# A change to a kernel

A Trainium2 kernel in Tile for eight cores. Each change is traced through the code before it is run; then its result is given, and at the end why.

## The inputs

From the reference program:

~~~python
kernel_name = 'mk_seq_postln_d1_jaxref_r4_49c945'
_drawn_inputs = setup_float32
def setup_float32(seed: int=0):
    np.random.seed(seed)
    _w = jnp.asarray
    def _L0_attn_setup():
        import jax, jax.numpy as jnp
        import numpy as np
        DIM_MODEL = 512
        DQK = 64
        DV = 64
        NUM_HEADS = 32
        NUM_GROUPS = 8
        H_PER_G = NUM_HEADS // NUM_GROUPS
        ROPE_THETA = 10000.0
        RMS_EPS = 1e-06
        def _rope(x):
            d = x.shape[-1]
            s = x.shape[-2]
            inv_freq = 1.0 / ROPE_THETA ** (jnp.arange(0, d, 2, dtype=jnp.float32) / d)
            ang = jnp.arange(s, dtype=jnp.float32)[:, None] * inv_freq[None, :]
            cos, sin = (jnp.cos(ang), jnp.sin(ang))
            x1, x2 = (x[..., :d // 2], x[..., d // 2:])
            return jnp.concatenate([x1 * cos - x2 * sin, x2 * cos + x1 * sin], axis=-1)
        key = jax.random.key(0)
        k1, k2, k3 = jax.random.split(key, 3)
        b, s = (2, 512)
        concat = NUM_HEADS * DQK + NUM_GROUPS * (DQK + DV)
        x = jax.random.normal(k1, (b, s, DIM_MODEL), dtype=jnp.float32)
        w_in = jax.random.normal(k2, (concat, DIM_MODEL), dtype=jnp.float32) * DIM_MODEL ** (-0.5)
        w_out = jax.random.normal(k3, (DIM_MODEL, NUM_HEADS * DV), dtype=jnp.float32) * (NUM_HEADS * DV) ** (-0.5)
        rms_w = jnp.ones((DIM_MODEL,), dtype=jnp.float32)
        return {'x': x, 'w_in': w_in, 'w_out': w_out, 'rms_w': rms_w}
    _L0_attn_in = _L0_attn_setup()
    def _L0_ffn_setup():
        import jax, jax.numpy as jnp
        import numpy as np
        def ternary_quantize(t, threshold, scale):
            return jnp.where(t > threshold, scale, jnp.where(t < -threshold, -scale, 0.0)).astype(t.dtype)
        key = jax.random.key(0)
        k1, k2, k3 = jax.random.split(key, 3)
        B, S, D = (4, 1024, 512)
        x = jax.random.normal(k1, (B, S, D), dtype=jnp.float32)
        weight = jax.random.normal(k2, (D, D), dtype=jnp.float32) * 0.02
        rram_variation = jax.random.normal(k3, (D, D), dtype=jnp.float32) * 0.05
        return {'x': x, 'weight': weight, 'rram_variation': rram_variation}
    _L0_ffn_in = _L0_ffn_setup()
    _d = {'L0_attn_x': _L0_attn_in['x'], 'L0_attn_w_in': _L0_attn_in['w_in'], 'L0_attn_w_out': _L0_attn_in['w_out'], 'L0_attn_rms_w': _L0_attn_in['rms_w'], 'L0_ffn_weight': _L0_ffn_in['weight'], 'L0_ffn_rram_variation': _L0_ffn_in['rram_variation']}
    _x0 = _d['L0_attn_x']
    _d['L0_attn_x'] = jax.random.normal(jax.random.fold_in(jax.random.key(0), 1), (2, 1024, 512), dtype=_x0.dtype)
    del _x0
    return _d
def setup_float32(seed=0):
    import zlib
    import numpy as np
    out = dict(_drawn_inputs(seed))
    spreads = {'L0_attn_rms_w': (1.0, 0.2)}
    factors = {}
    for name, (base, spread) in spreads.items():
        noise = np.random.default_rng([zlib.crc32(name.encode()), seed]).standard_normal(out[name].shape)
        drawn = base * np.exp(spread * noise) if base else spread * noise
        out[name] = jnp.asarray(drawn.astype(out[name].dtype))
    for name, factor in factors.items():
        out[name] = (out[name] * factor).astype(out[name].dtype)
    return out
def setup_inputs():
    return {k: jnp.asarray(v).astype(jnp.bfloat16) for k, v in setup_float32(0).items()}
~~~

## The kernel

This version passes the check below.

~~~python
import numpy as np
import ml_dtypes
from concourse import mybir, bass
from concourse.libnrt import (PhysicalAddress, get_dma_mask_from_physical, logical_to_physical_core_id)
ET = mybir.EngineType
AF = mybir.ActivationFunctionType
OP = mybir.AluOpType
BF = mybir.dt.bfloat16
F32 = mybir.dt.float32
bf16 = ml_dtypes.bfloat16
def input_shard_spec():
    return {
        "L0_attn_x": ("core_a", None, None),
        "L0_attn_w_out": (None, ("core_b", "hbm")),
    }
def _peer(arm, r):
    lg = arm.logical - arm.logical % 8 + r
    ph = logical_to_physical_core_id(lg, arm.node_id_4, trn_type="TRN2")
    pa = PhysicalAddress.from_phys(ph, node_id=arm.node_id_4)
    return pa, get_dma_mask_from_physical(int(arm) % 128, ph)
def _pick(mask, lo, n):
    e = [k for k in range(16) if mask >> k & 1]
    return sum(1 << k for k in e[lo:lo + n])
def _tables():
    d, s = 64, 1024
    inv = 1.0 / 10000.0 ** (np.arange(0, d, 2, dtype=np.float32) / d)
    ang = np.arange(s, dtype=np.float32)[:, None] * inv[None, :].astype(np.float32)
    cos, sin = np.cos(ang).T, np.sin(ang).T
    c = np.concatenate([cos] * 4, 0)
    sn = np.concatenate([-sin, sin, -sin, sin], 0)
    ident = np.eye(128, dtype=np.float32)
    rot = np.zeros((128, 128), np.float32)
    for m in range(128):
        rot[m ^ 32, m] = 1.0
    pair = 0.5 * (np.arange(128)[:, None] % 64 == np.arange(128)[None, :] % 64)
    return c.astype(bf16), sn.astype(bf16), np.concatenate([ident, rot, 2 * ident], 1).astype(bf16), pair.astype(np.float32)
def kernel(tc, ins, outs):
    nc = tc.nc
    x, w_in, w_out = ins["L0_attn_x"], ins["L0_attn_w_in"], ins["L0_attn_w_out"]
    rms_w, fw, fv = ins["L0_attn_rms_w"], ins["L0_ffn_weight"], ins["L0_ffn_rram_variation"]
    out = outs[0]
    tcos, tsin, tmat, tpair = _tables()
    dcos = nc.inline_tensor(tcos, name="tcos")
    dsin = nc.inline_tensor(tsin, name="tsin")
    dmat = nc.inline_tensor(tmat, name="tmat")
    dpair = nc.inline_tensor(tpair, name="tpair")
    def mm(o, l, r, start, stop):
        nc.tensor.matmul(o, lhsT=l, rhs=r, start=start, stop=stop, skip_group_check=True)
    with (
        tc.tile_pool(name="const", bufs=1) as cp,
        tc.tile_pool(name="work", bufs=2) as wp,
        tc.tile_pool(name="psS", bufs=2, space=bass.MemoryType.PSUM) as psS,
        tc.tile_pool(name="psO", bufs=2, space=bass.MemoryType.PSUM) as psO,
        tc.tile_pool(name="psM", bufs=2, space=bass.MemoryType.PSUM) as psM,
        tc.manual_schedule(),
    ):
        xT = cp.tile([128, 4, 1024], BF, name="xT")
        wraw = cp.tile([128, 4, 768], BF, name="wraw")
        rw = cp.tile([128, 4], BF, name="rw")
        mats = cp.tile([128, 384], BF, name="mats")
        ident, rotm, ident2 = mats[:, 0:128], mats[:, 128:256], mats[:, 256:384]
        cosT = cp.tile([128, 1024], BF, name="cosT")
        sinT = cp.tile([128, 1024], BF, name="sinT")
        nc.sync.dma_start_transpose(out=xT[:, :, 0:256], in_=x[0, 0:256, :])
        sq4 = nc.sync.partition_id() % 4
        nc.sync.dma_start_transpose(out=wraw[:, :, 512:640], in_=w_in[bass.ds(sq4 * 128 + 2048, 128), :])
        nc.sync.dma_start_transpose(out=wraw[:, :, 0:512], in_=w_in[bass.ds(sq4 * 512, 512), :])
        nc.sync.dma_start_transpose(out=wraw[:, :, 640:768], in_=w_in[bass.ds(sq4 * 128 + 2560, 128), :])
        nc.scalar.dma_start(out=rw[:], in_=rms_w[:].rearrange("(k p) -> p k", p=128))
        nc.scalar.dma_start(out=cosT[:, 0:256], in_=dcos[:, 0:256])
        nc.scalar.dma_start(out=sinT[:, 0:256], in_=dsin[:, 0:256])
        nc.scalar.dma_start(out=mats[:], in_=dmat[:, :])
        nc.scalar.preload_act_table_set("natural_log_exp_and_others")
        for b in range(1, 4):
            nc.sync.dma_start_transpose(out=xT[:, :, b * 256:(b + 1) * 256], in_=x[0, b * 256:(b + 1) * 256, :])
        nc.sync.dma_start(out=cosT[:, 256:1024], in_=dcos[:, 256:1024])
        nc.sync.dma_start(out=sinT[:, 256:1024], in_=dsin[:, 256:1024])
        woT = cp.tile([128, 4, 512], BF, name="woT")
        fT = cp.tile([128, 4, 512], BF, name="fT")
        vT = cp.tile([128, 4, 512], BF, name="vT")
        nc.sync.dma_start_transpose(out=woT[:], in_=w_out[:, :])
        nc.sync.dma_start_transpose(out=fT[:], in_=fw[:, :])
        nc.sync.dma_start_transpose(out=vT[:], in_=fv[:, :])
        pair = cp.tile([128, 128], F32, name="pair")
        nc.sync.dma_start(out=pair[:], in_=dpair[:, :])
        xres = [cp.tile([128, 512 if e == 0 else 256], BF, name=f"xres{e}") for e in range(3)]
        nc.sync.dma_start(out=xres[0][:], in_=x[0, bass.ds(sq4 * 128, 128), :])
        for e in (1, 2):
            for o in range(2):
                nc.sync.dma_start(out=xres[e][64 * o:64 * o + 64, :],
                                  in_=x[0, bass.ds(sq4 * 64 + 256 + 256 * e, 64), o * 256:(o + 1) * 256])
        eps5 = cp.tile([128, 1], F32, name="eps5")
        eps6 = cp.tile([128, 1], F32, name="eps6")
        nc.vector.memset(eps5[:], 1e-5)
        nc.vector.memset(eps6[:], 1e-6)
        ln33 = cp.tile([128, 1], F32, name="ln33")
        nc.vector.memset(ln33[:], float(np.log(0.33)))
        ones = cp.tile([128, 128], BF, name="ones")
        nc.vector.memset(ones[:], 1.0)
        v1 = cp.tile([128, 8, 2, 65], BF, name="v1")
        nc.vector.memset(v1[:, :, :, 64:65], 1.0)
        rcv = [cp.tile([128, 4, 512 if e == 0 else 256], BF, name=f"rcv{e}") for e in range(3)]
        g = [cp.tile([128, 8 if e == 0 else 4, 512], BF, name=f"g{e}") for e in range(3)]
        for e in range(3):
            nc.gpsimd.memset(g[e][:], 0.0)
        wT = cp.tile([128, 4, 768], BF, name="wT")
        qk = cp.tile([128, 5, 1024], BF, name="qk")
        ob = cp.tile([128, 8, 512], BF, name="ob")
        oT = cp.tile([128, 4, 1024], BF, name="oT")
        wfT = cp.tile([128, 4, 512], BF, name="wfT")
        def scale_w(part):
            for k in range(4):
                if part == "q":
                    o = wT[:, k, 0:512].rearrange("p (h g d) -> p g h d", h=4, g=2)
                    i = wraw[:, k, 0:512].rearrange("p (g h d) -> p g h d", h=4, g=2)
                else:
                    c = 512 if part == "k" else 640
                    o, i = wT[:, k, c:c + 128], wraw[:, k, c:c + 128]
                nc.vector.tensor_scalar(out=o, in0=i, scalar1=rw[:, k:k + 1], scalar2=None, op0=OP.mult)
        rb, cs, s4s, qss = {}, {}, {}, {}
        def prep0(b):
            bs = slice(b * 256, (b + 1) * 256)
            sq = wp.tile([128, 4, 256], BF, name="sq")
            nc.scalar.activation(out=sq[:], in_=xT[:, :, bs], func=AF.Square)
            s2 = wp.tile([128, 2, 256], BF, name="s2")
            nc.vector.tensor_tensor(out=s2[:], in0=sq[:, 0:2, :], in1=sq[:, 2:4, :], op=OP.add)
            s4 = wp.tile([128, 256], BF, name="s4")
            nc.vector.tensor_tensor(out=s4[:], in0=s2[:, 0, :], in1=s2[:, 1, :], op=OP.add)
            s4s[b] = s4
        def prep1(b):
            bs = slice(b * 256, (b + 1) * 256)
            s4 = s4s.pop(b)
            ps = psM.tile([128, 258], F32, name="pss", tag="M")
            mm(ps[:, 0:256], ones[:], s4[:], True, True)
            for j in range(2):
                mm(ps[:, 256 + j:257 + j], s4[:, j * 128:(j + 1) * 128], ones[:, 0:1], True, True)
            lr = wp.tile([128, 258], F32, name="lr")
            nc.scalar.activation(out=lr[:], in_=ps[:], func=AF.Ln, scale=1.0 / 512, bias=eps6[:])
            r = wp.tile([128, 258], F32, name="rb")
            nc.scalar.activation(out=r[:], in_=lr[:], func=AF.Exp, scale=-0.5)
            c = wp.tile([128, 2, 256], BF, name="cs")
            nc.vector.tensor_tensor(out=c[:, 0, :], in0=cosT[:, bs], in1=r[:, 0:256], op=OP.mult)
            nc.vector.tensor_tensor(out=c[:, 1, :], in0=sinT[:, bs], in1=r[:, 0:256], op=OP.mult)
            rb[b], cs[b] = r, c
        def feats(f):
            return slice(512, 640) if f == 0 else slice((f - 1) * 128, f * 128)
        def proj(b, f0, n):
            bs = slice(b * 256, (b + 1) * 256)
            ps = psM.tile([128, 512], F32, name="ps", tag="M")
            for j in range(n):
                for k in range(4):
                    mm(ps[:, j * 256:(j + 1) * 256], wT[:, k, feats(f0 + j)], xT[:, k, bs], k == 0, k == 3)
            if n == 1:
                for j in range(2):
                    for k in range(4):
                        mm(ps[:, 256 + j * 128:384 + j * 128], xT[:, k, b * 256 + j * 128:b * 256 + (j + 1) * 128],
                           wT[:, k, 640:768], k == 0, k == 3)
            m = n * 256
            qs = wp.tile([128, 512], BF, name="qs", bufs=3)
            nc.scalar.copy(out=qs[:, 0:m], in_=ps[:, 0:m])
            if n == 1:
                for j in range(2):
                    nc.vector.tensor_scalar(out=v1[:, 2 * b + j, :, 0:64],
                                            in0=ps[:, 256 + j * 128:384 + j * 128].rearrange("p (g d) -> p g d", g=2),
                                            scalar1=rb[b][:, 256 + j:257 + j], scalar2=None, op0=OP.mult)
            qss[b, f0] = qs
        def rope(b, f0, n):
            bs = slice(b * 256, (b + 1) * 256)
            m = n * 256
            qs = qss.pop((b, f0))
            pr = psM.tile([128, 512], F32, name="pr", tag="M")
            mm(pr[:, 0:m], rotm, qs[:, 0:m], True, True)
            c = cs[b]
            cb = c[:, 0, :].unsqueeze(1).to_broadcast([128, n, 256])
            sb = c[:, 1, :].unsqueeze(1).to_broadcast([128, n, 256])
            t1 = wp.tile([128, 2, 256], BF, name="t1")
            nc.vector.tensor_tensor(out=t1[:, 0:n], in0=qs[:, 0:m].rearrange("p (j t) -> p j t", j=n), in1=cb, op=OP.mult)
            t2 = wp.tile([128, 2, 256], BF, name="t2")
            nc.vector.tensor_tensor(out=t2[:, 0:n], in0=pr[:, 0:m].rearrange("p (j t) -> p j t", j=n), in1=sb, op=OP.mult)
            nc.vector.tensor_tensor(out=qk[:, f0:f0 + n, bs], in0=t1[:, 0:n], in1=t2[:, 0:n], op=OP.add)
        def block(b):
            return [lambda: proj(b, 0, 2), lambda: proj(b, 2, 2), lambda: rope(b, 0, 2), lambda: proj(b, 4, 1),
                    lambda: rope(b, 2, 2), lambda: rope(b, 4, 1)]
        def ffn_weights(a):
            t = wp.tile([128, 512], BF, name="ft")
            nc.vector.tensor_scalar(out=t[:], in0=fT[:, a, :], scalar1=0.2, scalar2=None, op0=OP.is_gt)
            u = wp.tile([128, 512], BF, name="fu")
            nc.vector.scalar_tensor_tensor(out=u[:], in0=fT[:, a, :], scalar=-0.2, in1=t[:], op0=OP.is_lt, op1=OP.subtract)
            t3 = wp.tile([128, 512], BF, name="ft3")
            nc.vector.tensor_scalar(out=t3[:], in0=vT[:, a, :], scalar1=-0.5, scalar2=None, op0=OP.mult)
            nc.vector.scalar_tensor_tensor(out=wfT[:, a, :], in0=u[:], scalar=0.3, in1=t3[:], op0=OP.mult, op1=OP.add)
        its = [(c, h, i) for c in range(4) for h in range(4) for i in range(c + 1)]
        P, po = {}, {}
        def qk_it(n):
            c, h, i = its[n]
            diag = i == 0
            pair = c if diag else i - 1
            s = psS.tile([128, 2, 512], F32, name="s", tag="S")
            for sub in range(2):
                kb = 2 * pair + sub
                q0 = 128 if diag and sub else 0
                for gg in range(2):
                    sl = slice(64 * gg, 64 * gg + 64)
                    mm(s[:, gg, sub * 256:sub * 256 + 256 - q0], qk[sl, 0, kb * 128:(kb + 1) * 128],
                       qk[sl, 1 + h, c * 256 + q0:(c + 1) * 256], True, True)
            m = 384 if diag else 512
            p = wp.tile([128, 2, 512], BF, name="p", bufs=5)
            nc.scalar.activation(out=p[:, :, 0:m], in_=s[:, :, 0:m], func=AF.Exp, scale=0.125)
            if diag:
                pd = p[:].rearrange("p g (s q) -> p g s q", s=2)[:, :, :, 0:128]
                nc.gpsimd.affine_select(out=pd, in_=pd, pattern=[[0, 2], [0, 2], [1, 128]], base=0,
                                        channel_multiplier=-1, compare_op=OP.is_ge, fill=0.0)
            P[n] = p
        def pv_it(n):
            c, h, i = its[n]
            diag = i == 0
            pair = c if diag else i - 1
            if diag:
                po[c, h] = psO.tile([128, 2, 2, 65], F32, name="po")
            p = P.pop(n)
            first = diag
            for sub in range(2):
                for gg in range(2):
                    for qb in range(2):
                        if diag and sub and not qb:
                            continue
                        col = sub * 256 + (0 if diag and sub else qb * 128)
                        mm(po[c, h][:, gg, qb, :], p[:, gg, col:col + 128], v1[:, 2 * pair + sub, gg, :], first, i == c)
                        first = False
            if i == c:
                o = po.pop((c, h))
                rl = wp.tile([128, 2, 2, 1], F32, name="rl")
                nc.vector.reciprocal(out=rl[:], in_=o[:, :, :, 64:65])
                nc.vector.tensor_tensor(
                    out=ob[:, 2 * c:2 * c + 2, :].rearrange("p q (g h d) -> p g q h d", g=2, h=4)[:, :, :, h, :],
                    in0=o[:, :, :, 0:64], in1=rl[:].to_broadcast([128, 2, 2, 64]), op=OP.mult)
        def turn(c, hp, pool=psM, tag="M"):
            pt = pool.tile([128, 2, 256], BF, name="pt", tag=tag)
            for gg in range(2):
                for qb in range(2):
                    o = gg * 256 + hp * 128
                    nc.tensor.transpose(pt[:, gg, qb * 128:(qb + 1) * 128], ob[:, 2 * c + qb, o:o + 128], ident)
            nc.vector.tensor_copy(out=oT[:].rearrange("p (g hp) t -> p hp g t", g=2)[:, hp, :, c * 256:(c + 1) * 256], in_=pt[:])
        def stats(z, halves):
            st = wp.tile([128, 6], F32, name="st")
            nc.vector.bn_stats(out=st[:], in_=z)
            mv = wp.tile([128, 2], F32, name="mv")
            nc.vector.bn_aggr(out=mv[:], in_=st[:])
            lv = wp.tile([128, 1], F32, name="lv")
            if not halves:
                nc.scalar.activation(out=lv[:], in_=mv[:, 1:2], func=AF.Ln, bias=eps5[:])
                return mv[:, 0:1], lv
            nc.vector.scalar_tensor_tensor(out=mv[:, 1:2], in0=mv[:, 0:1], scalar=mv[:, 0:1], in1=mv[:, 1:2],
                                           op0=OP.mult, op1=OP.add)
            pm = psO.tile([128, 2], F32, name="pm", tag="po")
            mm(pm[:], pair[:], mv[:], True, True)
            m2 = wp.tile([128, 2], F32, name="m2")
            nc.vector.tensor_copy(out=m2[:], in_=pm[:])
            nv = wp.tile([128, 1], F32, name="nv")
            nc.vector.scalar_tensor_tensor(out=nv[:], in0=m2[:, 0:1], scalar=m2[:, 0:1], in1=m2[:, 1:2],
                                           op0=OP.mult, op1=OP.subtract)
            nc.scalar.activation(out=lv[:], in_=nv[:], func=AF.Ln, scale=-1.0, bias=eps5[:])
            return m2[:, 0:1], lv
        with tc.tile_pool(name="keep", bufs=1) as kp:
          go = {}
          its_done = set()
          def run(tokens):
            for t in tokens.split():
                f, arg = t[0], t[1:]
                if f == "q":
                    qk_it(int(arg))
                elif f == "p":
                    pv_it(int(arg))
                elif f in "ABC":
                    proj(int(arg), 2 * "ABC".index(f), 2 if f != "C" else 1)
                elif f in "abc":
                    rope(int(arg), 2 * "abc".index(f), 2 if f != "c" else 1)
                elif f == "s":
                    prep0(int(arg))
                elif f == "S":
                    prep1(int(arg))
                elif f == "w":
                    scale_w(arg)
                elif f == "f":
                    ffn_weights(int(arg))
                elif f == "T":
                    turn(int(arg[0]), int(arg[1]))
                else:
                    go[t]()
          run("s0 wk S0 wq A0 wv s1 B0 a0 C0 b0 q0 c0 S1 A1 q1 s2 B1 q2 a1 C1 q3 p0 p1 b1 S2 p2 p3 c1")
          run("q4 q5 A2 q6 p4 p5 B2 s3 q7 p6 a2 q8 p7 C2 S3 q9 p8 b2 q10 p9 A3 q11 p10 c2 p11 B3 ")
          with tc.collective(replica_groups=[list(range(8))],
                             shared_outs=[t[:] for t in rcv + g], sems=6) as cc:
            snd = {}
            def part0(e, t, ks=(0, 2, 1, 3)):
                t0 = (0, 512, 768)[e] + t * 128
                if (e, t) not in go:
                    go[e, t] = psM.tile([128, 512], F32, name="pw", tag="M")
                ps = go[e, t]
                for k in ks:
                    mm(ps[:], oT[:, k, t0:t0 + 128], woT[:, k, :], k == 0, k == 3)
            def part1(e, t, eng):
                if e not in snd:
                    snd[e] = kp.tile([128, 4 if e == 0 else 2, 512], BF, name=f"snd{e}")
                ps = go.pop((e, t))
                (nc.scalar.copy if eng == "a" else nc.vector.tensor_copy)(out=snd[e][:, t, :], in_=ps[:])
            def send(e):
                for arm in tc.SwitchCoreId([ET.Pool]):
                    me = arm.logical % 8
                    tr = []
                    def put(s, d, pa, mask):
                        tr.append(bass.RemoteDMATransfer(
                            srcs=[bass.Src(s)], dsts=[bass.Dst(d, rid=pa.rid, pnc=pa.pnc, write_sem=cc.sems[e].sem)],
                            dma_engine_mask=mask))
                    for i in range(4):
                        pa, m = _peer(arm, me - me % 4 + i)
                        if e == 0:
                            put(snd[e][:, i, :], rcv[e][:, me % 4, :], pa, _pick(m, 4 * i, 4))
                        else:
                            for o in range(2):
                                put(snd[e][64 * (i % 2):64 * (i % 2) + 64, i // 2, o * 256:(o + 1) * 256],
                                    rcv[e][64 * o:64 * o + 64, me % 4, :], pa, _pick(m, 4 * i + 2 * o, 2))
                    cc.remote_dma_fused(tr)
                cc.wait_inc(cc.sems[e], 16, acquire=[rcv[e][:]], expected_ns=3500)
            def tail(e):
                halves = e > 0
                w = 256 if halves else 512
                z = psM.tile([128, 512], F32, name="z", tag="M")[:, 0:w]
                mm(z, ident2, xres[e][:], True, False)
                for i in range(4):
                    mm(z, ident, rcv[e][:, i, :], False, i == 3)
                mean, lv = stats(z, halves)
                yield
                th = wp.tile([128, 1], F32, name="th")
                nc.scalar.activation(out=th[:], in_=lv[:], func=AF.Exp, scale=0.5, bias=ln33[:])
                rs = wp.tile([128, 1], F32, name="rs")
                nc.scalar.activation(out=rs[:], in_=lv[:], func=AF.Exp, scale=-0.5)
                lo = wp.tile([128, 1], F32, name="lo")
                nc.vector.tensor_tensor(out=lo[:], in0=mean, in1=th[:], op=OP.subtract)
                a = wp.tile([128, 512], BF, name="a")[:, 0:w]
                nc.vector.tensor_scalar(out=a, in0=z, scalar1=mean, scalar2=th[:], op0=OP.subtract, op1=OP.is_gt)
                nq = wp.tile([128, 512], BF, name="nq")[:, 0:w]
                nc.vector.scalar_tensor_tensor(out=nq, in0=z, scalar=lo[:], in1=a, op0=OP.is_lt, op1=OP.subtract)
                x1 = wp.tile([128, 512], F32, name="x1")[:, 0:w]
                nc.vector.tensor_scalar(out=x1, in0=z, scalar1=mean, scalar2=rs[:], op0=OP.subtract, op1=OP.mult)
                yield
                pt = psM.tile([128, 4, 128], BF, name="pt2", tag="M")
                for k in range(w // 128):
                    nc.tensor.transpose(pt[:, k, :], nq[:, k * 128:(k + 1) * 128], ident)
                nqT = wp.tile([128, 4, 128], BF, name="nqT")
                nc.vector.tensor_copy(out=nqT[:, 0:w // 128, :], in_=pt[:, 0:w // 128, :])
                yield
                hp = psM.tile([128, 512], F32, name="hp", tag="M")[:, 0:w]
                for k in range(4):
                    if halves:
                        for o in range(2):
                            mm(hp[64 * o:64 * o + 64], nqT[:, k % 2, 64 * (k // 2):64 * (k // 2) + 64],
                               wfT[:, k, o * 256:(o + 1) * 256], k == 0, k == 3)
                    else:
                        mm(hp, nqT[:, k, :], wfT[:, k, :], k == 0, k == 3)
                z2 = wp.tile([128, 512], F32, name="z2")[:, 0:w]
                nc.vector.tensor_tensor(out=z2, in0=hp, in1=x1, op=OP.add)
                yield
                mean, lv = stats(z2, halves)
                yield
                rs = wp.tile([128, 1], F32, name="rs2")
                nc.scalar.activation(out=rs[:], in_=lv[:], func=AF.Exp, scale=-0.5)
                o_ = kp.tile([128, w], BF, name=f"o{e}")
                nc.vector.tensor_scalar(out=o_[:], in0=z2, scalar1=mean, scalar2=rs[:], op0=OP.subtract, op1=OP.mult)
                yield
                for arm in tc.SwitchCoreId([ET.Pool]):
                    me = arm.logical % 8
                    pa, m = _peer(arm, 0)
                    q = me % 4
                    tr = []
                    for o in range(2):
                        if halves:
                            s = o_[64 * o:64 * o + 64, :]
                            d = g[e][64 * (q % 2):64 * (q % 2) + 64, 2 * (me // 4) + q // 2, o * 256:(o + 1) * 256]
                        else:
                            s, d = o_[:, o * 256:(o + 1) * 256], g[e][:, me, o * 256:(o + 1) * 256]
                        tr.append(bass.RemoteDMATransfer(
                            srcs=[bass.Src(s)], dsts=[bass.Dst(d, rid=pa.rid, pnc=pa.pnc, write_sem=cc.sems[3 + e].sem)],
                            dma_engine_mask=_pick(m, 4 * o, 4)))
                    cc.remote_dma_fused(tr)
                    if me == 0:
                        cc.wait_inc(cc.sems[3 + e], 64, acquire=[g[e][:]], expected_ns=3500)
                r0, n = ((0, 4), (512, 2), (768, 2))[e]
                for b in range(2):
                    nc.sync.dma_start(out=out[b, r0:r0 + n * 128, :].rearrange("(j p) m -> p j m", p=128),
                                      in_=g[e][:, n * b:n * b + n, :])
            for e in range(3):
                it = tail(e)
                for j in range(8):
                    go[f"t{e}{j}"] = lambda it=it: next(it, None)
                go[f"X{e}"] = lambda e=e: send(e)
                for t in range(4):
                    go[f"m{e}{t}"] = lambda e=e, t=t: part0(e, t)
                    go[f"e{e}{t}a"] = lambda e=e, t=t: part1(e, t, "a")
                    go[f"e{e}{t}v"] = lambda e=e, t=t: part1(e, t, "v")
            go["g2"] = lambda: [part0(2, t, (0, 2)) for t in range(2)]
            go["G2"] = lambda: [part0(2, t, (1, 3)) for t in range(2)]
            go["U3"] = lambda: turn(3, 1, psS, "S")
            run("q12 q13 a3 C3 q14 p12 p13 b3 q15 p14 T00 q16 p15 c3 q17 p16 T01 f0 q18 p17 T10 q19 p18 T11 f1 "
                "q20 p19 m00 q21 p20 e00a m01 f2 q22 p21 e01v m02 q23 p22 e02a m03 p23 e03v f3 X0")
            run("q24 q25 T20 q26 p24 p25 T21 q27 p26 m10 q28 p27 e10v m11 q29 p28 e11a X1 t00 q30 p29 t01 q31 p30 p31 t02 q32 "
                "t03 q33 p32 t04 t10 q34 p33 t05 t11 q35 p34 t06 p35 T30 q36 t12 t07 q37 p36 t13 q38 p37 t14 q39 p38 t15 t16 g2 p39 t17 "
                "U3 G2 e20a e21v X2 t20 t21 t22 t23 t24 t25 t26 t27")
~~~

## The check

Each version is built for the chip and then run in the instruction-level simulator with its race detector on. The run must end, and the outputs must be finite and agree with the reference within bounds. A version can fail by a data race, a semaphore race, a deadlock, NaN or inf, wrong values, a read of memory that it has not written, or a refusal by the build. The simulator fills memory that was never written with NaN and refuses most reads of bytes that still belong to an earlier tile. Tile gives a tile its slot at its first write; tiles of one tag take their slots in the order in which the code first writes them, while other ready work may be reordered; a deadlock over slots is found when the kernel is built.

## Change 1, to the kernel above

~~~diff
--- before.py
+++ after.py
@@ -97,6 +97,8 @@
         nc.vector.memset(ln33[:], float(np.log(0.33)))
         ones = cp.tile([128, 128], BF, name="ones")
         nc.vector.memset(ones[:], 1.0)
+        zeros = cp.tile([128, 512], BF, name="zeros")
+        nc.vector.memset(zeros[:], 0.0)
         v1 = cp.tile([128, 8, 2, 65], BF, name="v1")
         nc.vector.memset(v1[:, :, :, 64:65], 1.0)
         rcv = [cp.tile([128, 4, 512 if e == 0 else 256], BF, name=f"rcv{e}") for e in range(3)]
@@ -117,7 +119,7 @@
                     c = 512 if part == "k" else 640
                     o, i = wT[:, k, c:c + 128], wraw[:, k, c:c + 128]
                 nc.vector.tensor_scalar(out=o, in0=i, scalar1=rw[:, k:k + 1], scalar2=None, op0=OP.mult)
-        rb, cs, s4s, qss = {}, {}, {}, {}
+        rb, cs, s4s, qss, qrs = {}, {}, {}, {}, {}
         def prep0(b):
             bs = slice(b * 256, (b + 1) * 256)
             sq = wp.tile([128, 4, 256], BF, name="sq")
@@ -136,9 +138,9 @@
                 mm(ps[:, 256 + j:257 + j], s4[:, j * 128:(j + 1) * 128], ones[:, 0:1], True, True)
             lr = wp.tile([128, 258], F32, name="lr")
             nc.scalar.activation(out=lr[:], in_=ps[:], func=AF.Ln, scale=1.0 / 512, bias=eps6[:])
-            r = wp.tile([128, 258], F32, name="rb")
+            r = cp.tile([128, 258], F32, name=f"rb{b}")
             nc.scalar.activation(out=r[:], in_=lr[:], func=AF.Exp, scale=-0.5)
-            c = wp.tile([128, 2, 256], BF, name="cs")
+            c = cp.tile([128, 2, 256], BF, name=f"cs{b}")
             nc.vector.tensor_tensor(out=c[:, 0, :], in0=cosT[:, bs], in1=r[:, 0:256], op=OP.mult)
             nc.vector.tensor_tensor(out=c[:, 1, :], in0=sinT[:, bs], in1=r[:, 0:256], op=OP.mult)
             rb[b], cs[b] = r, c
@@ -155,32 +157,35 @@
                     for k in range(4):
                         mm(ps[:, 256 + j * 128:384 + j * 128], xT[:, k, b * 256 + j * 128:b * 256 + (j + 1) * 128],
                            wT[:, k, 640:768], k == 0, k == 3)
-            m = n * 256
-            qs = wp.tile([128, 512], BF, name="qs", bufs=3)
-            nc.scalar.copy(out=qs[:, 0:m], in_=ps[:, 0:m])
+            if b not in qss:
+                qss[b] = cp.tile([128, 5, 256], BF, name=f"qs{b}")
+            nc.scalar.copy(out=qss[b][:, f0:f0 + n, :], in_=ps[:, 0:n * 256].rearrange("p (j t) -> p j t", j=n))
             if n == 1:
                 for j in range(2):
                     nc.vector.tensor_scalar(out=v1[:, 2 * b + j, :, 0:64],
                                             in0=ps[:, 256 + j * 128:384 + j * 128].rearrange("p (g d) -> p g d", g=2),
                                             scalar1=rb[b][:, 256 + j:257 + j], scalar2=None, op0=OP.mult)
-            qss[b, f0] = qs
+        def rotate(b):
+            qrs[b] = cp.tile([128, 5, 256], BF, name=f"qr{b}")
+            for i in range(4):
+                nc.sync.dma_start(out=qrs[b][32 * i:32 * i + 32], in_=qss[b][32 * (i ^ 1):32 * (i ^ 1) + 32])
         def rope(b, f0, n):
             bs = slice(b * 256, (b + 1) * 256)
-            m = n * 256
-            qs = qss.pop((b, f0))
-            pr = psM.tile([128, 512], F32, name="pr", tag="M")
-            mm(pr[:, 0:m], rotm, qs[:, 0:m], True, True)
+            qs = qss[b][:, f0:f0 + n, :]
+            if b in qrs:
+                pr = qrs[b][:, f0:f0 + n, :]
+            else:
+                pt = psM.tile([128, 512], F32, name="pr", tag="M")
+                mm(pt[:, 0:n * 256], rotm, qs.rearrange("p j t -> p (j t)"), True, True)
+                pr = pt[:, 0:n * 256].rearrange("p (j t) -> p j t", j=n)
             c = cs[b]
             cb = c[:, 0, :].unsqueeze(1).to_broadcast([128, n, 256])
             sb = c[:, 1, :].unsqueeze(1).to_broadcast([128, n, 256])
-            t1 = wp.tile([128, 2, 256], BF, name="t1")
-            nc.vector.tensor_tensor(out=t1[:, 0:n], in0=qs[:, 0:m].rearrange("p (j t) -> p j t", j=n), in1=cb, op=OP.mult)
-            t2 = wp.tile([128, 2, 256], BF, name="t2")
-            nc.vector.tensor_tensor(out=t2[:, 0:n], in0=pr[:, 0:m].rearrange("p (j t) -> p j t", j=n), in1=sb, op=OP.mult)
+            t1 = wp.tile([128, 5, 256], BF, name="t1")
+            nc.vector.tensor_tensor(out=t1[:, 0:n], in0=qs, in1=cb, op=OP.mult)
+            t2 = wp.tile([128, 5, 256], BF, name="t2")
+            nc.vector.tensor_tensor(out=t2[:, 0:n], in0=pr, in1=sb, op=OP.mult)
             nc.vector.tensor_tensor(out=qk[:, f0:f0 + n, bs], in0=t1[:, 0:n], in1=t2[:, 0:n], op=OP.add)
-        def block(b):
-            return [lambda: proj(b, 0, 2), lambda: proj(b, 2, 2), lambda: rope(b, 0, 2), lambda: proj(b, 4, 1),
-                    lambda: rope(b, 2, 2), lambda: rope(b, 4, 1)]
         def ffn_weights(a):
             t = wp.tile([128, 512], BF, name="ft")
             nc.vector.tensor_scalar(out=t[:], in0=fT[:, a, :], scalar1=0.2, scalar2=None, op0=OP.is_gt)
@@ -241,26 +246,31 @@
                     o = gg * 256 + hp * 128
                     nc.tensor.transpose(pt[:, gg, qb * 128:(qb + 1) * 128], ob[:, 2 * c + qb, o:o + 128], ident)
             nc.vector.tensor_copy(out=oT[:].rearrange("p (g hp) t -> p hp g t", g=2)[:, hp, :, c * 256:(c + 1) * 256], in_=pt[:])
-        def stats(z, halves):
+        def stats(z, halves, res):
             st = wp.tile([128, 6], F32, name="st")
             nc.vector.bn_stats(out=st[:], in_=z)
             mv = wp.tile([128, 2], F32, name="mv")
             nc.vector.bn_aggr(out=mv[:], in_=st[:])
             lv = wp.tile([128, 1], F32, name="lv")
             if not halves:
+                yield
                 nc.scalar.activation(out=lv[:], in_=mv[:, 1:2], func=AF.Ln, bias=eps5[:])
-                return mv[:, 0:1], lv
+                res.extend([mv[:, 0:1], lv])
+                return
             nc.vector.scalar_tensor_tensor(out=mv[:, 1:2], in0=mv[:, 0:1], scalar=mv[:, 0:1], in1=mv[:, 1:2],
                                            op0=OP.mult, op1=OP.add)
-            pm = psO.tile([128, 2], F32, name="pm", tag="po")
+            yield
+            pm = psM.tile([128, 2], F32, name="pm", tag="M")
             mm(pm[:], pair[:], mv[:], True, True)
+            yield
             m2 = wp.tile([128, 2], F32, name="m2")
             nc.vector.tensor_copy(out=m2[:], in_=pm[:])
             nv = wp.tile([128, 1], F32, name="nv")
             nc.vector.scalar_tensor_tensor(out=nv[:], in0=m2[:, 0:1], scalar=m2[:, 0:1], in1=m2[:, 1:2],
                                            op0=OP.mult, op1=OP.subtract)
+            yield
             nc.scalar.activation(out=lv[:], in_=nv[:], func=AF.Ln, scale=-1.0, bias=eps5[:])
-            return m2[:, 0:1], lv
+            res.extend([m2[:, 0:1], lv])
         with tc.tile_pool(name="keep", bufs=1) as kp:
           go = {}
           its_done = set()
@@ -275,6 +285,14 @@
                     proj(int(arg), 2 * "ABC".index(f), 2 if f != "C" else 1)
                 elif f in "abc":
                     rope(int(arg), 2 * "abc".index(f), 2 if f != "c" else 1)
+                elif f == "R":
+                    rotate(int(arg))
+                elif f == "r":
+                    rope(int(arg), 0, 5)
+                elif f == "W":
+                    pw = psM.tile([128, 512], F32, name="pw", tag="M")
+                    for _ in range(int(arg)):
+                        mm(pw[:], ones[:], zeros[:], True, True)
                 elif f == "s":
                     prep0(int(arg))
                 elif f == "S":
@@ -287,8 +305,8 @@
                     turn(int(arg[0]), int(arg[1]))
                 else:
                     go[t]()
-          run("s0 wk S0 wq A0 wv s1 B0 a0 C0 b0 q0 c0 S1 A1 q1 s2 B1 q2 a1 C1 q3 p0 p1 b1 S2 p2 p3 c1")
-          run("q4 q5 A2 q6 p4 p5 B2 s3 q7 p6 a2 q8 p7 C2 S3 q9 p8 b2 q10 p9 A3 q11 p10 c2 p11 B3 ")
+          run("W12 s0 wk S0 wq A0 wv B0 s1 a0 C0 b0 s2 c0 S1 A1 B1 s3 q0 C1 R1 q1 S2 A2 q2 q3 p0 p1 B2 r1 C2 R2 p2 p3 S3")
+          run("q4 q5 A3 q6 q7 p4 p5 B3 r2 q8 q9 p6 p7 C3 R3 q10 q11 p8 p9 T00 T01 q12 q13 p10 p11 r3")
           with tc.collective(replica_groups=[list(range(8))],
                              shared_outs=[t[:] for t in rcv + g], sems=6) as cc:
             snd = {}
@@ -329,12 +347,15 @@
                 mm(z, ident2, xres[e][:], True, False)
                 for i in range(4):
                     mm(z, ident, rcv[e][:, i, :], False, i == 3)
-                mean, lv = stats(z, halves)
-                yield
+                yield
+                res = []
+                yield from stats(z, halves, res)
+                mean, lv = res
                 th = wp.tile([128, 1], F32, name="th")
                 nc.scalar.activation(out=th[:], in_=lv[:], func=AF.Exp, scale=0.5, bias=ln33[:])
                 rs = wp.tile([128, 1], F32, name="rs")
                 nc.scalar.activation(out=rs[:], in_=lv[:], func=AF.Exp, scale=-0.5)
+                yield
                 lo = wp.tile([128, 1], F32, name="lo")
                 nc.vector.tensor_tensor(out=lo[:], in0=mean, in1=th[:], op=OP.subtract)
                 a = wp.tile([128, 512], BF, name="a")[:, 0:w]
@@ -347,6 +368,7 @@
                 pt = psM.tile([128, 4, 128], BF, name="pt2", tag="M")
                 for k in range(w // 128):
                     nc.tensor.transpose(pt[:, k, :], nq[:, k * 128:(k + 1) * 128], ident)
+                yield
                 nqT = wp.tile([128, 4, 128], BF, name="nqT")
                 nc.vector.tensor_copy(out=nqT[:, 0:w // 128, :], in_=pt[:, 0:w // 128, :])
                 yield
@@ -358,13 +380,15 @@
                                wfT[:, k, o * 256:(o + 1) * 256], k == 0, k == 3)
                     else:
                         mm(hp, nqT[:, k, :], wfT[:, k, :], k == 0, k == 3)
+                yield
                 z2 = wp.tile([128, 512], F32, name="z2")[:, 0:w]
                 nc.vector.tensor_tensor(out=z2, in0=hp, in1=x1, op=OP.add)
-                yield
-                mean, lv = stats(z2, halves)
-                yield
+                res = []
+                yield from stats(z2, halves, res)
+                mean, lv = res
                 rs = wp.tile([128, 1], F32, name="rs2")
                 nc.scalar.activation(out=rs[:], in_=lv[:], func=AF.Exp, scale=-0.5)
+                yield
                 o_ = kp.tile([128, w], BF, name=f"o{e}")
                 nc.vector.tensor_scalar(out=o_[:], in0=z2, scalar1=mean, scalar2=rs[:], op0=OP.subtract, op1=OP.mult)
                 yield
@@ -391,8 +415,7 @@
                                       in_=g[e][:, n * b:n * b + n, :])
             for e in range(3):
                 it = tail(e)
-                for j in range(8):
-                    go[f"t{e}{j}"] = lambda it=it: next(it, None)
+                go[f"t{e}"] = lambda it=it: next(it, None)
                 go[f"X{e}"] = lambda e=e: send(e)
                 for t in range(4):
                     go[f"m{e}{t}"] = lambda e=e, t=t: part0(e, t)
@@ -401,8 +424,7 @@
             go["g2"] = lambda: [part0(2, t, (0, 2)) for t in range(2)]
             go["G2"] = lambda: [part0(2, t, (1, 3)) for t in range(2)]
             go["U3"] = lambda: turn(3, 1, psS, "S")
-            run("q12 q13 a3 C3 q14 p12 p13 b3 q15 p14 T00 q16 p15 c3 q17 p16 T01 f0 q18 p17 T10 q19 p18 T11 f1 "
-                "q20 p19 m00 q21 p20 e00a m01 f2 q22 p21 e01v m02 q23 p22 e02a m03 p23 e03v f3 X0")
-            run("q24 q25 T20 q26 p24 p25 T21 q27 p26 m10 q28 p27 e10v m11 q29 p28 e11a X1 t00 q30 p29 t01 q31 p30 p31 t02 q32 "
-                "t03 q33 p32 t04 t10 q34 p33 t05 t11 q35 p34 t06 p35 T30 q36 t12 t07 q37 p36 t13 q38 p37 t14 q39 p38 t15 t16 g2 p39 t17 "
-                "U3 G2 e20a e21v X2 t20 t21 t22 t23 t24 t25 t26 t27")
+            run("q14 q15 p12 p13 T10 T11 f0 q16 q17 p14 p15 m00 e00a f1 q18 q19 p16 p17 m01 e01v f2 q20 q21 p18 p19 m02 e02a f3 "
+                "q22 q23 p20 p21 m03 e03v X0 q24 q25 p22 p23 T20 T21")
+            run("q26 q27 p24 p25 m10 e10a m11 e11v X1 q28 q29 p26 p27 t0 t0 q30 q31 p28 p29 t0 t0 q32 q33 t1 p30 p31 t0 t0 t1 q34 q35 t1 p32 p33 t0 t0 t1 t0 "
+                "q36 q37 t0 t1 p34 p35 t0 t1 t0 T30 q38 q39 t0 t1 p36 p37 t1 t1 t1 p38 t1 p39 t1 g2 t1 t1 t1 t1 U3 t1 t1 t1 G2 e20a e21v X2 " + "t0 t1 " * 6 + "t2 " * 20)
~~~

### Trace

1. The diff, hunk by hunk.
- `zeros` [128,512] BF: new constant, set to 0.0.
- `qrs` dict added.
- `rb{b}` and `cs{b}` move from `wp` (two slots) to `cp`, one tile per b.
- `proj` writes into `qss[b]` [128,5,256]. `rotate` makes `qrs[b]` by four SBUF-to-SBUF DMAs. `rope` takes either `qrs` or the PE rotation, and t1/t2 grow to five planes. `block` goes.
- `stats` becomes a generator, and its `pm` moves from psO tag "po" to psM tag "M".
- `run` gains R, r and W. The first two token strings change.
- `tail` gets more yields. `t{e}` replaces the indexed step tokens, and the last two strings change.

2. `zeros` and W. `nc.vector.memset(zeros[:], 0.0)` is written before the first `run`, as is `ones`. Twelve matmuls [128x128]x[128x512] each fill one 2 KiB bank, every one with start and stop, and `pw` has no reader. Its bank frees after the twelfth. Harmless.

3. `rb`/`cs` per b. Names `rb0`..`rb3` give separate tiles, as `rcv{e}` already does in the same pool. C1 reads `rb[1]` after S1, C2 after S2 (`S2 A2 q2 q3 p0 p1 B2 r1 C2`), and C3 after S3. `s4` has two slots: s1 and s2 are open when S1 consumes s1, and s3 follows S1. Closed.

4. `proj` and `rotate`. Are all five planes written before R reads them? For b=1 the order is `A1 B1 s3 q0 C1 R1`; A writes planes 0-1, B 2-3, C 4. For b=2: `A2`, `B2`, `C2 R2`. For b=3: `A3`, `B3`, `C3 R3`. Each DMA copies 32 partitions from quadrant i^1 to quadrant i: 0 gets 1, 1 gets 0, 2 gets 3, 3 gets 2. That equals `rot[m ^ 32, m] = 1.0`. The four DMAs together cover all 128 partitions of `qrs[b]`. The copy is BF to BF, so a sync DMA may carry it.

5. `rope`. For b=0, `a0 b0 c0` come before R0 would exist, so the PE path runs with n=2, 2, 1, its `pt` at most 512 fp32, one bank. For b=1..3, n=5: t1, t2, cb and `qk[:, 0:5, bs]` are all [128,5,256]. All operands start at partition 0. VectorE reads at most one PSUM tensor. q4 comes after r1, q12 after r2 and q24 after r3. Legal and ordered.

6. Space. Added per partition: zeros 1 KiB, rb and cs about 4, qs 7, qr 7.5, t1/t2 6, near 26 KiB. Constants are near 96 KiB and the work and keep pools about 55, so the sum stays tens of KiB under the usable 208. PSUM: psS 2x2 banks, psO 2, psM 2, eight in all.

7. P and attention order. `p` has five slots; the largest count open is four (q4..q7 before p4). T00/T01 come after p3; T10/T11 after p11; T20/T21 after p23; T30 needs h=0,1 of c=3, n 24..31, done by p31. m00..m03 follow T00..T11, and each `pw` is drained by the next e token. X0 follows e03v and X1 follows e11v.

8. Steps of `tail(0)` by yields: 1 z; 2 bn_stats, bn_aggr; 3 Ln, th, rs; 4 lo, a, nq, x1 (last read of z); 5 transposes into pt; 6 nqT; 7 hp; 8 z2, bn_stats, bn_aggr; 9 Ln, rs2; 10 o_; 11 send. Steps of `tail(1)`: 1 z; 2 bn and sum; 3 pm matmul; 4 m2 (last read of pm), nv; 5 Ln, th, rs; 6 lo..x1 (last read of z); 7 pt; 8 nqT; 9 hp; 10 z2, bn; 11 pm; 12 m2, nv; 13 Ln, rs2; 14 o_; 15 send.

9. Do the two interleaved tails fit in psM's two "M" slots? By the string:
- `t0 t0`: e0 steps 1, 2; z0 open.
- `t0 t0`: steps 3, 4; z0 ends.
- `t1`: e1 step 1, z1 open.
- `t0 t0`: steps 5, 6; pt0 opens and ends.
- `t1`: e1 step 2.
- `q34 q35 t1`: e1 step 3, pm1 open. Open: z1, pm1, both slots.
- `p32 p33 t0 t0`: e0 steps 7, 8. hp0 is a third M tile.
- `t1`: e1 step 4, only here `nc.vector.tensor_copy(out=m2[:], in_=pm[:])`.

z1 ends at e1 step 6, later still. So hp0 can get a slot only once the m2 copy has run.

10. Is this a cycle? VectorE's written order is `z2 = hp + x1` (step 8), bn_stats, bn_aggr, then the m2 copy. z2 waits for the hp0 matmul; hp0 waits for pm1's slot; pm1's slot waits for the m2 copy; that copy stands behind z2 on VectorE. The Trainium skill's PSUM page states that VectorE's queue is strict FIFO, so nothing passes z2 on the engine. The loop is closed if the instructions keep the written order, which `tc.manual_schedule()` names as its purpose. Only a scheduler that lifts the m2 copy over the blocked z2 would break it: m2 reads nothing of e0, and its tag is unblocked. The internals of `manual_schedule` are not printed.

11. Did the old code meet this? Old `pm` used tag "po", and its old matmul and m2 copy stood in one token, as did hp and z2. The move to "M", with a yield between the matmul and the copy, is what makes the third tile.

12. Rest of the M trace. `t0 t1` brings e0 steps 9, 10 and e1 5, 6, so z1 is gone before T30. pt1 is steps 7, 8; hp1 9, 10; pm 11, 12, ended before g2. g2 then holds both slots; e1 steps 13-15 take no M tile, U3 uses psS, and e20a/e21v drain both. `t2` runs 15 steps alone. Work tags mv, x1, rs with two slots hold across the overlap: mv of e0 ends at step 4, and e1's mv ends at its step 3.

13. Collective waits: each core sends before it waits, and the counts are unchanged. The Pool's affine_select for q36 precedes e0 step 11. No loop there.

14. Weighing. One fault stands: hp0 asks for an "M" slot while z1 and pm1 hold both, and pm1's reader is written after hp0's reader on VectorE. No other place yields a wrong value or an unwritten read. Under an order kept as written the build should find a slot deadlock; a pass would need the m2 copy to be hoisted. The forecast is a deadlock.

Verdict before the run: it deadlocks (chance of passing: 22 in 100).

### Result

The version deadlocked.

~~~text
concourse.bass_interp.DeadlockException: Deadlock detected!
Tile hp_2214 (needed by I-2215, InstMatmult from kernel.py::48) is waiting for a slot of tag 'M' of pool 'psM' (bufs=2); all of that tag's slots are held by pm_2197, z_2145.
If the tiles on a line above must be live at the same time, raise bufs= for their tag or give some of them another tag.
Core 0, ins I-2216, InstMatmult from kernel.py::48 deadlocked waiting for instruction I-2215, InstMatmult from kernel.py::48 to start in instruction I-2216
Core 0, ins I-2217, InstMatmult from kernel.py::48 deadlocked waiting for instruction I-2216, InstMatmult from kernel.py::48 to start in instruction I-2217
Core 0, ins I-2220, InstTensorTensor from kernel.py::385 deadlocked waiting for instruction I-2218, InstMatmult from kernel.py::48 to complete in instruction I-2220
Core 0, ins I-2222, InstBNStats from kernel.py::251 deadlocked waiting for instruction I-2220, InstTensorTensor from kernel.py::385 to complete in instruction I-2222
Core 0, ins I-2224, InstBNStatsAggregate from kernel.py::253 deadlocked waiting for instruction I-2222, InstBNStats from kernel.py::251 to complete in instruction I-2224
Core 0, ins I-2227, InstTensorCopy from kernel.py::267 deadlocked waiting for instruction I-2224, InstBNStatsAggregate from kernel.py::253 to start in instruction I-2227
Core 0, ins I-2229, InstTensorScalarPtr from kernel.py::269 deadlocked waiting for instruction I-2227, InstTensorCopy from kernel.py::267 to complete in instruction I-2229
Core 0, ins I-2230, InstActivation from kernel.py::257 deadlocked waiting for instruction I-2224, InstBNStatsAggregate from kernel.py::253 to complete in instruction I-2230
Core 0, ins I-2232, InstActivation from kernel.py::390 deadlocked 
~~~

## Trying a fix

Step 9 of the trace found this fault, and step 10 the closed loop: tile hp_2214, needed by I-2215, is e0's hp0, while z_2145 and pm_2197 are z1 and pm1. The repair must put pm1's reader, I-2227, ahead of hp0.

~~~diff
--- before.py
+++ after.py
@@ -427,4 +427,4 @@
             run("q14 q15 p12 p13 T10 T11 f0 q16 q17 p14 p15 m00 e00a f1 q18 q19 p16 p17 m01 e01v f2 q20 q21 p18 p19 m02 e02a f3 "
                 "q22 q23 p20 p21 m03 e03v X0 q24 q25 p22 p23 T20 T21")
-            run("q26 q27 p24 p25 m10 e10a m11 e11v X1 q28 q29 p26 p27 t0 t0 q30 q31 p28 p29 t0 t0 q32 q33 t1 p30 p31 t0 t0 t1 q34 q35 t1 p32 p33 t0 t0 t1 t0 "
+            run("q26 q27 p24 p25 m10 e10a m11 e11v X1 q28 q29 p26 p27 t0 t0 q30 q31 p28 p29 t0 t0 q32 q33 t1 p30 p31 t0 t0 t1 q34 q35 t1 p32 p33 t1 t0 t0 t0 "
                 "q36 q37 t0 t1 p34 p35 t0 t1 t0 T30 q38 q39 t0 t1 p36 p37 t1 t1 t1 p38 t1 p39 t1 g2 t1 t1 t1 t1 U3 t1 t1 t1 G2 e20a e21v X2 " + "t0 t1 " * 6 + "t2 " * 20)
~~~

With e1 step 4 before e0 step 7, the m2 copy releases pm1, and hp0 shares the two M slots with z1 alone. After the moved tokens both tails stand at the same steps as before, 9 and 4. Later M tiles fit, and no work tag needs a third slot. PSUM and SBUF totals are unchanged. The remaining risk is a race or wrong value that the deadlock hid, perhaps in the rotation DMAs; it looks small. Chance of passing: 88 in 100.

The patched version passed the check.

The run confirms the reordered tokens; the patched version was not run on a chip. It cures the fault: pm1's reader now precedes hp0, with no check loosened and every `yield` kept. It gives up only the placing of e0 steps 7 and 8 between e1's pm matmul and its m2 copy. The try's "must" is too strong: the message also names more buffers or another tag. PSUM's eight banks are all taken, so psM cannot have a third buffer beside the other pools as they stand; another tag for pm was not tried. A recount shows no other place to mend. That no two-slot work tag needs a third slot agrees with the run; tag `p`, with five slots, does hold up to four tiles.

## Why change 1 failed

A slot of tag "M" stays held until its tile's last access, read or write, has run, and here the written order is kept, so when both slots are held, at least one holder's last access must not stand behind work that waits for a further slot. Here both did: the readers of pm1 and of z1 are written behind z2, which waits for hp0. This comes from the code and the message. Before the change, `tag="po"` kept pm out of psM, and its matmul and copy shared one token.

On a chip. The build stops while the instructions are being ordered, so no program exists and nothing reaches a chip.

The trace in hindsight. The forecast of a deadlock was right, by the right cause; steps 9 and 10 decided it.

Step 10 left open whether the scheduler hoists the copy, since the internals of `tc.manual_schedule()` are not printed; the message settles that it does not. The patched version passed with the copy written earlier, which agrees.

False steps: step 6, "work and keep pools about 55", recounts to about 60 KiB (50 and 10), which makes the sum about 182 KiB, still under the usable 208. Step 12, "e0 steps 9, 10 and e1 5, 6": the lone `t0` before q36 runs step 9, and the `t0 t1` pairs before T30 run e0 10 and 11 with e1 5 and 6; its conclusion stands. No second fault was named, and none showed.

To carry over. When a change cuts interleaved generators into finer tokens or moves a tile to a shared PSUM tag, and the written order is kept as under `tc.manual_schedule()`, list the open tiles of that tag at every token in written order, and wherever a further tile is asked for while all slots are held, check that at least one holder's last access, read or write, does not stand, on its engine or through the data it waits for, behind work that waits for that further tile. In the patched version z1's last reader still does, and pm1's no longer does, which is enough.
